# Node projection as split float32r matmuls, with a re-staged Vector pipeline, tile-path buffers moved onto the gather buffer, and an earlier edge scan in the block loop

A Trainium2 kernel in raw Bass, reviewed for correctness before it was run.

## The reference

~~~python
import numpy as np
import jax
import jax.numpy as jnp
def _softmax(x, axis=-1):
    return jax.nn.softmax(x, axis=axis)
def _gelu(x):
    return jax.nn.gelu(x, approximate=True)
def _silu(x):
    return jax.nn.silu(x)
def _sigmoid(x):
    return jax.nn.sigmoid(x)
def _layernorm(x, axis=-1, eps=1e-05):
    m = jnp.mean(x, axis=axis, keepdims=True)
    v = jnp.var(x, axis=axis, keepdims=True)
    return (x - m) / jnp.sqrt(v + eps)
def _scatter_add(tgt, idx, src, axis=0):
    return tgt.at[idx].add(src)
def _segment_sum(src, seg, n):
    return jax.ops.segment_sum(src, seg, n)
kernel_name = 'mk_gnn_resnorm_d1_gnn_r8_062f89'
def setup_inputs(seed: int=0):
    np.random.seed(seed)
    _w = jnp.asarray
    def _rec_inputs():
        import jax
        import jax.numpy as jnp
        _gk = jax.random.key(seed)
        x = -0.0003713 + 1 * jax.random.normal(jax.random.fold_in(_gk, 1), (12500, 256), jnp.float32)
        src = jax.random.randint(jax.random.fold_in(_gk, 2), (200000,), 0, 12500, jnp.int32)
        dst = jax.random.randint(jax.random.fold_in(_gk, 3), (200000,), 0, 12500, jnp.int32)
        _o = jnp.argsort(dst, stable=True)
        src = src[_o]
        dst = dst[_o]
        return (x, src, dst)
    x, src, dst = _rec_inputs()
    def _L0_gnn_setup():
        import jax, jax.numpy as jnp
        import numpy as np
        N_NODES = 6250
        N_EDGES = 50000
        D_IN = 256
        EMBED = 256
        HEADS = 8
        HEAD_DIM = EMBED // HEADS
        def mish(x):
            return x * jnp.tanh(jax.nn.softplus(x))
        key = jax.random.key(seed)
        ks = jax.random.split(key, 8)
        nodes = jax.random.normal(ks[0], (N_NODES, D_IN), dtype=jnp.float32)
        senders = jax.random.randint(ks[1], (N_EDGES,), 0, N_NODES, dtype=jnp.int32)
        receivers = jax.random.randint(ks[2], (N_EDGES,), 0, N_NODES, dtype=jnp.int32)
        s = 1.0 / np.sqrt(D_IN)
        Wi = jax.random.normal(ks[3], (D_IN, HEADS, HEAD_DIM), dtype=jnp.float32) * s
        bi = jnp.zeros((HEADS, HEAD_DIM), dtype=jnp.float32)
        Wj = jax.random.normal(ks[4], (D_IN, HEADS, HEAD_DIM), dtype=jnp.float32) * s
        bj = jnp.zeros((HEADS, HEAD_DIM), dtype=jnp.float32)
        a_w = jax.random.normal(ks[5], (HEAD_DIM,), dtype=jnp.float32) / np.sqrt(HEAD_DIM)
        a_b = jnp.zeros((), dtype=jnp.float32)
        return {'nodes': nodes, 'senders': senders, 'receivers': receivers, 'Wi': Wi, 'bi': bi, 'Wj': Wj, 'bj': bj, 'a_w': a_w, 'a_b': a_b}
    _L0_gnn_all = _L0_gnn_setup()
    _L0_gnn_in = {k: v for k, v in _L0_gnn_all.items() if k in ('Wi', 'bi', 'Wj', 'bj', 'a_w', 'a_b')}
    del _L0_gnn_all
    return {'x': x, 'src': src, 'dst': dst, 'L0_gnn_Wi': _L0_gnn_in['Wi'], 'L0_gnn_bi': _L0_gnn_in['bi'], 'L0_gnn_Wj': _L0_gnn_in['Wj'], 'L0_gnn_bj': _L0_gnn_in['bj'], 'L0_gnn_a_w': _L0_gnn_in['a_w'], 'L0_gnn_a_b': _L0_gnn_in['a_b']}
def reference(x, src, dst, L0_gnn_Wi, L0_gnn_bi, L0_gnn_Wj, L0_gnn_bj, L0_gnn_a_w, L0_gnn_a_b):
    import jax
    import jax.numpy as jnp
    def _L0_gnn_ref(nodes, senders, receivers, Wi, bi, Wj, bj, a_w, a_b):
        import jax, jax.numpy as jnp
        import numpy as np
        N_NODES = 6250
        N_EDGES = 50000
        D_IN = 256
        EMBED = 256
        HEADS = 8
        HEAD_DIM = EMBED // HEADS
        def mish(x):
            return x * jnp.tanh(jax.nn.softplus(x))
        n = nodes.shape[0]
        sent = jnp.einsum('ed,dhk->ehk', nodes[senders], Wi) + bi
        recv = jnp.einsum('ed,dhk->ehk', nodes[receivers], Wj) + bj
        x = mish(sent + recv)
        logits = jnp.einsum('ehk,k->eh', x, a_w) + a_b
        maxs = jax.ops.segment_max(logits, receivers, num_segments=n)
        unnorm = jnp.exp(logits - maxs[receivers])
        denom = jax.ops.segment_sum(unnorm, receivers, num_segments=n)
        weights = unnorm / denom[receivers]
        messages = sent * weights[:, :, None]
        out = jax.ops.segment_sum(messages, receivers, num_segments=n)
        return out.reshape(n, -1)
    x = _layernorm(x + _L0_gnn_ref(x, src, dst, L0_gnn_Wi, L0_gnn_bi, L0_gnn_Wj, L0_gnn_bj, L0_gnn_a_w, L0_gnn_a_b), axis=-1)
    return x
_drawn_inputs = setup_inputs
def setup_inputs(seed=0):
    import zlib
    import numpy as np
    out = dict(_drawn_inputs(seed))
    spreads = {'L0_gnn_bi': (0.0, 0.1), 'L0_gnn_bj': (0.0, 0.735)}
    factors = {}
    for name, (base, spread) in spreads.items():
        noise = np.random.default_rng([zlib.crc32(name.encode()), seed]).standard_normal(out[name].shape)
        drawn = base * np.exp(spread * noise) if base else spread * noise
        out[name] = jnp.asarray(drawn.astype(out[name].dtype))
    for name, factor in factors.items():
        out[name] = (out[name] * factor).astype(out[name].dtype)
    return out
~~~

## The kernel before

This version passed the check below.

Parts that the change does not touch are left out, as marked.

~~~python
from contextlib import ExitStack
import concourse.bass as bass
from concourse import mybir
F32 = mybir.dt.float32
F32R = mybir.dt.float32r
I32 = mybir.dt.int32
ALU = mybir.AluOpType
ACT = mybir.ActivationFunctionType
P = 128
D = 256
HEADS = 8
HD = D // HEADS
TILES = 18
GROUP = 3
GROUPS = TILES // GROUP
COLS = GROUP * P
BLOCK_EDGES = TILES * P
FRAME = TILES + 2
ROW = D + HEADS
XBUFS = 4
BATCH = 3
BIG = 1.0e30
STEP = 2.0 ** 90
NO_NODE = 1 << 14
E_MAX = 1.0e9
EPS = 1e-5
# ... lines 27 to 56 left out
def gnn_program(nc, x, src, dst, wi, bi, wj, bj, aw, ab, out):
# ... lines 58 to 63 left out
    s_dram = nc.dram_tensor("sent_rows", [blocks * P, D], F32).ap()
    r_dram = nc.dram_tensor("received_rows", [blocks * P, 2 * D], F32).ap()
    srcp = nc.dram_tensor("src_padded", [n_edges + BLOCK_EDGES], I32).ap()
    dstp = nc.dram_tensor("dst_padded", [edge_tiles * P + BLOCK_EDGES], I32).ap()
    state = nc.dram_tensor("node_states", [(blocks + 1) * P, ROW + HEADS], F32).ap()
    ptr_dram = nc.dram_tensor("row_starts", [bounds], I32).ap()
    ctx = ExitStack()
    with ctx:
        def sb(name, shape, dt=F32):
            return ctx.enter_context(nc.sbuf_tensor(name, shape, dt))
        def sem(name):
            return ctx.enter_context(nc.semaphore(name))
# ... lines 76 to 87 left out
        bound_i = sb("bound_i", [P, 1], I32)
        bound = sb("bound", [P, 1])
        before = sb("before", [P, edge_tiles])
        n_tiles_before = sb("n_tiles_before", [P, 1])
        at_tile = sb("at_tile", [P, 1])
        at_tile_i = sb("at_tile_i", [P, 1], I32)
        edge_row = sb("edge_row", [P, P], I32)
        before_row = sb("before_row", [P, P])
        n_before = sb("n_before", [P, 1])
        starts_i = sb("starts_i", [P, 1], I32)
        starts = sb("starts", [1, bounds], I32)
        xt = sb("xt", [P, XBUFS, D])
        xT = sb("xT", [P, 2, 2, P])
        sr = sb("sr", [P, XBUFS, 2 * D])
        rhl = sb("rhl", [P, XBUFS, 2, D], F32R)
        src_i = sb("src_i", [P, 3, TILES], I32)
        dst_i = sb("dst_i", [P, 3, TILES], I32)
        s_buf = sb("s_buf", [P, 3, TILES, ROW])
        r_buf = sb("r_buf", [P, 3, 2, D], F32R)
        nbase = sb("nbase", [P, 3])
        dl = sb("dl", [P, 3, TILES])
        dlb = sb("dlb", [P, 3, TILES])
        sel = sb("sel", [P, 3, TILES, P])
        selT = sb("selT", [P, 2, COLS], F32R)
        e_buf = sb("e_buf", [P, 2, 2, COLS])
# ... lines 113 to 137 left out
        rs1 = sb("rs1", [P, 1])
        y_buf = sb("y_buf", [P, 3, D])
        drops = sb("drops", [P, 1])
        unfit = sb("unfit", [1, 4])
        runs = sb("runs", [1, blocks])
        plan = sb("plan", [1, 1], I32)
        aw_row = sb("aw_row", [P, HD])
        g_src = sb("g_src", [P, 1], I32)
        g_dst = sb("g_dst", [P, 1], I32)
        g_node = sb("g_node", [P, 1], I32)
        g_row = sb("g_row", [P, 1], I32)
        g_dstf = sb("g_dstf", [P, 1])
        g_sp = sb("g_sp", [P, ROW])
        g_r = sb("g_r", [P, 2 * D])
        g_old = sb("g_old", [P, ROW + HEADS])
        g_new = sb("g_new", [P, ROW + HEADS])
        g_like = sb("g_like", [P, P])
        g_pen = sb("g_pen", [P, P])
        g_logit0 = sb("g_logit0", [P, HEADS])
        g_logit = sb("g_logit", [P, HEADS])
        g_max = sb("g_max", [P, HEADS])
        g_drop = sb("g_drop", [P, HEADS])
        g_args = sb("g_args", [P, 2, HEADS])
        g_fade = sb("g_fade", [P, HEADS])
        h_flat = h_buf[:, :, :, :].rearrange("p a b c -> p (a b c)")
        g_z, g_e, g_h = (h_flat[:, n * D:(n + 1) * D] for n in range(3))
        g_masked = e_buf[:, :, :, :].rearrange("p a b c -> p (a b c)")[:, 0:HEADS * P].rearrange(
            "p (h e) -> p h e", e=P)
        sel_flat = sel[:, :, :, :].rearrange("p a b c -> p (a b c)")
        edge_here = sel_flat[:, 0:edge_tiles].bitcast(I32)
        edge_next = sel_flat[:, edge_tiles:2 * edge_tiles].bitcast(I32)
        above = sel_flat[:, 2 * edge_tiles:3 * edge_tiles]
        z_ps = ctx.enter_context(nc.psum_tensor("z_ps", [P, 2, 2, 512], F32))
        pm = ctx.enter_context(nc.psum_tensor("pm", [P, 4, 512], F32))
        selT_ps = pm[:, 0, 0:COLS]
        acc_ps = pm[:, 1, 0:ROW]
        lt_ps = pm[0:32 * GROUP, 2, 0:P]
# ... lines 175 to 187 left out
        s_pool_const = sem("s_pool_const")
        s_dve_const = sem("s_dve_const")
        s_firsts_f = sem("s_firsts_f")
        s_bc = sem("s_bc")
        s_at = sem("s_at")
        s_edge_row = sem("s_edge_row")
        s_starts_i = sem("s_starts_i")
        s_starts_d = sem("s_starts_d")
        s_starts = sem("s_starts")
        s_setup = sem("s_setup")
        s_xt = [sem(f"s_xt{a}") for a in range(XBUFS)]
        s_xtr = sem("s_xtr")
        s_xT = sem("s_xT")
        s_proj = sem("s_proj")
        s_sr = sem("s_sr")
        s_rhi = sem("s_rhi")
        s_rlo = sem("s_rlo")
        s_s_out = [sem(f"s_s_out{a}") for a in range(XBUFS)]
        s_r_out = [sem(f"s_r_out{a}") for a in range(XBUFS)]
        src_in = [sem(f"src_in{k}") for k in range(3)]
        dst_in = [sem(f"dst_in{k}") for k in range(3)]
        r_in = [sem(f"r_in{k}") for k in range(3)]
        x_in = [sem(f"x_in{k}") for k in range(3)]
        gathered = [[sem(f"gathered{k}_{g}") for g in range(GROUPS)] for k in range(3)]
        y_out = sem("y_out")
# ... lines 213 to 285 left out
        block = ctx.enter_context(nc.Block())
        def iterations(eng, body, first=-1, last=None, peeled=1):
            last = blocks + 3 if last is None else last
            turns = max((blocks - 2) // 3, peeled)
            for c in range(first, min(3 * peeled, last + 1)):
                body(Block_(0, c, blocks))
            if turns > peeled:
                with eng.Fori(peeled, turns) as u:
                    for c in range(3):
                        body(Block_(u, c, blocks, peeled))
            for c in range(3 * turns, last + 1):
                body(Block_(0, c, blocks))
        def projected_tiles(eng, body):
            turns = (blocks - 1) // XBUFS
            for a in range(XBUFS):
                body(0, a)
            if turns > 1:
                with eng.Fori(1, turns) as v:
                    for a in range(XBUFS):
                        body(v, a)
            for a in range(blocks - XBUFS * turns):
                body(turns, a)
        def past(v, a, n):
            return (XBUFS * v + a if isinstance(v, int) else XBUFS + a) >= n
        def stored(a):
            return 16 * -(-(blocks - a) // XBUFS)
        @block.sync
        def _(sp):
            sp.dma_start(firsts_i[0:1, :], dst.rearrange("(a e) -> a e", a=1)[:, 0:n_edges:P],
                         allow_slow_non_contiguous=True).then_inc(s_first, 16)
            for k in range(2):
                sp.dma_start(w_sb[:, k, 0:D], wi[k * P:(k + 1) * P, :]).then_inc(s_const, 16)
                sp.dma_start(w_sb[:, k, D:2 * D], wj[k * P:(k + 1) * P, :]).then_inc(s_const, 16)
            sp.dma_start(bias[:, 0:D], bi.broadcast_to([P, D])).then_inc(s_const, 16)
            sp.dma_start(bias[:, D:2 * D], bj.broadcast_to([P, D])).then_inc(s_const, 16)
            for g in range(P // HD):
                sp.dma_start(aw_sb[g * HD:(g + 1) * HD, :], aw).then_inc(s_const, 16)
            sp.dma_start(ab_sb[:, :], ab.broadcast_to([P, 1])).then_inc(s_const, 16)
            sp.dma_start(aw_row[:, :], aw.rearrange("c a -> a c").broadcast_to([P, HD])).then_inc(s_const, 16)
            sp.dma_start(srcp[0:n_edges], src).then_inc(s_pad, 16)
            sp.dma_start(dstp[0:n_edges], dst).then_inc(s_pad, 16)
# ... lines 327 to 439 left out
        def _(pool):
# ... lines 441 to 460 left out
            def store_s(v, a):
                pool.wait_ge(s_sr, v * XBUFS + (a + 1))
                pool.sem_inc(pool_passed, 1)
                pool.dma_start(s_dram[bass.ds(v * (XBUFS * P) + a * P, P), :],
                               sr[:, a, 0:D]).then_inc(s_s_out[a], 16)
            projected_tiles(pool, store_s)
            for a in range(XBUFS):
                pool.wait_ge(s_s_out[a], stored(a))
            def refine(before):
                def step(n):
                    pool.wait_ge(newton, before * 5 + n)
                    pool.sem_inc(pool_passed, 1)
                pool.wait_ge(rs0_done, before + 1)
                pool.sem_inc(pool_passed, 1)
                pool.tensor_scalar(nt[:, 0:1], mv[:, 1:2], EPS, None, ALU.add).then_inc(newton, 1)
                step(1)
                pool.tensor_tensor(nt[:, 1:2], nt[:, 0:1], rs0[:, :], ALU.mult).then_inc(newton, 1)
                step(2)
                pool.tensor_tensor(nt[:, 2:3], nt[:, 1:2], rs0[:, :], ALU.mult).then_inc(newton, 1)
                step(3)
                pool.tensor_scalar(nt[:, 3:4], nt[:, 2:3], -0.5, 1.5, ALU.mult, ALU.add).then_inc(newton, 1)
                step(4)
                pool.tensor_tensor(rs1[:, :], nt[:, 3:4], rs0[:, :], ALU.mult).then_inc(newton, 1)
            def blocks_path():
# ... lines 485 to 494 left out
                def penalties(b):
                    pool.wait_ge(ends_done, b.count(1, 1))
                    pool.sem_inc(pool_passed, 1)
                    if b.positive(1):
                        pool.wait_ge(carry_done, b.count(1))
                        pool.sem_inc(pool_passed, 1)
                    pool.tensor_tensor(penf[:, :, 1:P], dts[:, 1:2, 0:P - 1].broadcast_to([HEADS, 2, P - 1]),
                                       dts[:, ::-1, 1:P], ALU.subtract)
                    pool.tensor_tensor(penb[:, :, 0:P - 1], dts[:, :, 0:P - 1],
                                       dts[:, 0:1, 1:P].broadcast_to([HEADS, 2, P - 1]),
                                       ALU.subtract).then_inc(pens_done, 1)
                def body(j):
                    if j.exists:
                        pool.wait_ge(src_in[j.buf], j.uses(16))
# ... lines 509 to 537 left out
                    pool.sem_inc(g_tile_over, 1)
                with pool.Fori(0, blocks) as b:
                    refine(b)
            pool.wait_ge(s_plan, 1)
            plan_now = pool.value_load(plan[0:1, 0:1], min_val=0, max_val=1)
            with pool.If(plan_now == 0):
                blocks_path()
            with pool.Else():
                tiles_path()
        @block.scalar
        def _(act):
            act.preload_act_table_set("natural_log_exp_and_others")
            def project(v, a):
                act.wait_ge(s_xtr, v * XBUFS + (a + 1))
                if past(v, a, 2):
                    act.wait_ge(s_proj, v * XBUFS + (a - 1))
                act.activation(xT[:, a % 2].rearrange("p k n -> p (k n)"), z_ps[:, a % 2, 0, 0:2 * P],
                               ACT.Copy).then_inc(s_xT, 1)
                if past(v, a, 1):
                    split_hi(v, a - 1)
            def split_hi(v, a):
                act.wait_ge(s_sr, v * XBUFS + (a + 1))
                if past(v, a, XBUFS):
                    act.wait_ge(s_r_out[a % XBUFS], (v + a // XBUFS) * 16)
                act.activation(rhl[:, a % XBUFS, 0, :], sr[:, a % XBUFS, D:2 * D], ACT.Copy).then_inc(s_rhi, 1)
            projected_tiles(act, project)
            split_hi(0, blocks - 1)
            def blocks_path():
                def slot(i, g):
                    par = g % 2
                    if i.exists:
                        act.wait_ge(z_done, i.count(GROUPS, g + 1))
                        act.activation(e_buf[:, par], z_ps[:, par, :, 0:COLS], ACT.Exp).then_inc(exp_done, 1)
                    j, h = behind(i, g, 1)
                    if j.exists:
# ... lines 573 to 576 left out
                    if i.exists:
                        act.wait_ge(cut_done, i.count(GROUPS, g + 1))
                        act.activation(e_buf[:, par], e_buf[:, par], ACT.Square, bias=1.0).then_inc(sq_done, 1)
                    b = i.shift(-1)
                    if g == GROUPS - 1 and b.exists:
# ... lines 582 to 585 left out
                    if j.exists:
                        act.wait_ge(selT_tr, j.count(GROUPS, h + 1))
                        act.activation(selT[:, par, :], selT_ps, ACT.Copy).then_inc(selT_done, 1)
                    j, h = behind(i, g, 3)
                    if j.exists and h % BATCH == BATCH - 1:
# ... lines 591 to 593 left out
                        act.activation(
                            logit[:, j.buf, :, first:first + BATCH * GROUP].rearrange("p h (v t) -> p t v h", t=GROUP),
                            ltt_ps.rearrange("p (t q) -> p t q", t=GROUP)[:, :, 0:BATCH * HEADS].rearrange(
                                "p t (v h) -> p t v h", h=HEADS),
                            ACT.Identity, bias=ab_sb[:, 0:1]).then_inc(logit_done, 1)
                    b = i.shift(-1)
                    if b.exists and g == 1:
                        act.wait_ge(ends_tr, b.count(1, 1))
                        if b.positive(1):
                            act.wait_ge(pens_done, b.count(1))
                        act.activation(dts[:, :, :].rearrange("h a p -> h (a p)"), edge_first_ps,
                                       ACT.Copy).then_inc(ends_done, 1)
                    j, h = behind(i, g, 2)
                    if j.exists and h % BATCH == BATCH - 1:
                        w = h // BATCH
                        act.wait_ge(score_done, j.count(GROUPS, h + 1))
                        if j.positive(2, w):
                            act.wait_ge(ltt_done, j.count(2, w))
                        act.activation(lts[:, :], lt_ps, ACT.Copy).then_inc(lt_done, 1)
                    b = i.shift(-3)
                    if g == 2 and b.exists:
                        act.wait_ge(mv_done, b.count(1, 1))
                        act.activation(lnv[:, :], mv[:, 1:2], ACT.Ln, bias=eps_sb[:, 0:1]).then_inc(lnv_done, 1)
                    if i.exists:
                        act.wait_ge(sq_done, i.count(GROUPS, g + 1))
                        act.activation(e_buf[:, par], e_buf[:, par], ACT.Ln, bias=1.0).then_inc(ln_done, 1)
                    if g == 2 and b.exists:
                        act.wait_ge(lnv_done, b.count(1, 1))
                        act.activation(rs0[:, :], lnv[:, :], ACT.Exp, scale=-0.5).then_inc(rs0_done, 1)
                def body(i):
                    for g in range(GROUPS):
                        slot(i, g)
                iterations(act, body)
            def tiles_path():
                with act.Fori(0, edge_tiles) as t:
                    act.wait_ge(g_z_done, t + 1)
                    act.activation(g_e, g_z, ACT.Exp).then_inc(g_e_done, 1)
                    act.wait_ge(g_cut_done, t + 1)
                    act.activation(g_e, g_e, ACT.Square, bias=1.0).then_inc(g_q_step, 1)
                    act.wait_ge(g_q_step, t * 2 + 1)
                    act.activation(g_e, g_e, ACT.Ln, bias=1.0).then_inc(g_q_step, 1)
                    act.wait_ge(g_q_step, t * 2 + 2)
                    act.activation(g_e, g_e, ACT.Exp, scale=-1.0).then_inc(g_r_done, 1)
# ... lines 637 to 639 left out
                def finish(b):
                    act.wait_ge(mv_done, b + 1)
                    act.activation(lnv[:, :], mv[:, 1:2], ACT.Ln, bias=eps_sb[:, 0:1]).then_inc(lnv_done, 1)
                    act.wait_ge(lnv_done, b + 1)
                    act.activation(rs0[:, :], lnv[:, :], ACT.Exp, scale=-0.5).then_inc(rs0_done, 1)
# ... lines 645 to 650 left out
            with act.Else():
                tiles_path()
        @block.tensor
        def _(pe):
            pe.wait_ge(s_pool_const, 5)
            pe.wait_ge(s_firsts_f, 1)
            for c in range(0, edge_tiles, 512):
                m = min(512, edge_tiles - c)
                last = pe.matmul(pm[:, c // 512, 0:m], ones_row[0:1, :], firsts[0:1, c:c + m],
                                 start=True, stop=True)
            last.then_inc(s_bc, 1)
            def product(v, a):
                pe.wait_ge(s_xT, v * XBUFS + (a + 1))
                if past(v, a, 2):
                    pe.wait_ge(s_sr, v * XBUFS + (a - 1))
                for k in range(2):
                    last = pe.matmul(z_ps[:, a % 2, 1, :], xT[:, a % 2, k, :], w_sb[:, k, :], start=k == 0, stop=k == 1)
                last.then_inc(s_proj, 1)
            def project(v, a):
                pe.wait_ge(s_xt[a], v * 16 + 16)
                if past(v, a, 2):
                    pe.wait_ge(s_xT, v * XBUFS + (a - 1))
                for k in range(2):
                    last = pe.transpose(z_ps[:, a % 2, 0, k * P:(k + 1) * P], xt[:, a, k * P:(k + 1) * P], ident[:, :])
                last.then_inc(s_xtr, 1)
                if past(v, a, 1):
                    product(v, a - 1)
            pe.wait_ge(s_const, 16 * (8 + P // HD))
            projected_tiles(pe, project)
            product(0, blocks - 1)
            pe.wait_ge(s_setup, 1)
            pe.wait_ge(s_sr, blocks)
            pe.wait_ge(s_drops, 1)
            pe.matmul(pm[0:1, 3, 0:P], drops[:, 0:1], ident[:, :], start=True, stop=True).then_inc(s_drops_row, 1)
            def blocks_path():
                def slot(i, g):
                    par = g % 2
                    if i.exists:
                        k = i.buf
                        pe.wait_ge(selT_done, i.count(GROUPS, g + 1))
# ... lines 691 to 743 left out
                    if b.exists and g == 3:
                        pe.wait_ge(scan_done, b.count(1, 1))
                        pe.transpose(edge_first_ps[:, 0:P], fwd[:, :, TILES], ident[:, :])
                        pe.transpose(edge_first_ps[:, P:2 * P], bwd[:, :, 1], ident[:, :]).then_inc(scan_tr, 1)
                    if b.exists and g == 4:
                        pe.wait_ge(carry_done, b.count(1, 1))
                        for n in range(2):
                            last = pe.matmul(carry_ps[:, n * HEADS:(n + 1) * HEADS], carry[:, n, :],
# ... lines 752 to 754 left out
                    if j.exists:
# ... lines 756 to 761 left out
                        last.then_inc(out_done, 1)
                def body(i):
                    for g in range(GROUPS):
                        slot(i, g)
                iterations(pe, body)
            def tiles_path():
                with pe.Fori(0, edge_tiles) as t:
# ... lines 769 to 776 left out
                    pe.wait_ge(g_msg_done, t + 1)
                    pe.matmul(g_sum_ps, g_like[:, :], g_sp[:, :], start=True, stop=True).then_inc(g_sum_done, 1)
            pe.wait_ge(s_plan, 1)
            plan_now = pe.value_load(plan[0:1, 0:1], min_val=0, max_val=1)
# ... lines 781 to 785 left out
        def _(dve):
            dve.memset(score_w[:, :, :, :], 0.0).then_inc(s_dve_const, 1)
            dve.memset(pen[:, :, :], 0.0).then_inc(s_dve_const, 1)
            dve.memset(eps_sb[:, :], EPS).then_inc(s_dve_const, 1)
            dve.memset(carry[:, :, :], -BIG).then_inc(s_dve_const, 1)
            dve.memset(penf[:, :, :], 0.0).then_inc(s_dve_const, 1)
            dve.memset(penb[:, :, :], 0.0).then_inc(s_dve_const, 1)
            for k in range(3):
                dve.memset(nbase[:, k:k + 1], -float(P * k)).then_inc(s_dve_const, 1)
# ... lines 795 to 806 left out
            dve.wait_ge(s_firsts_f, 3)
            dve.reduce_sum(n_tiles_before[:, :], before[:, :], mybir.AxisListType.X).then_inc(s_firsts_f, 1)
            dve.wait_ge(s_firsts_f, 4)
            dve.tensor_scalar(at_tile[:, :], n_tiles_before[:, :], -1.0, 0.0, ALU.add, ALU.max).then_inc(s_firsts_f, 1)
            dve.wait_ge(s_firsts_f, 5)
            dve.tensor_copy(at_tile_i[:, :], at_tile[:, :]).then_inc(s_at, 1)
# ... lines 813 to 820 left out
            dve.reduce_sum(n_before[0:bounds, :], before_row[0:bounds, :], mybir.AxisListType.X).then_inc(s_firsts_f, 1)
            dve.wait_ge(s_firsts_f, 7)
            dve.scalar_tensor_tensor(starts_i[0:bounds, :], at_tile[0:bounds, :], float(P), n_before[0:bounds, :],
                                     ALU.mult, ALU.add).then_inc(s_starts_i, 1)
            dve.wait_ge(s_const, 16 * (8 + P // HD))
            for hf in range(2):
                for q in range(P // HD):
                    for v in range(BATCH):
                        at = v * HEADS + hf * (P // HD) + q
                        last = dve.tensor_scalar(score_w[q * HD:(q + 1) * HD, v, hf, at:at + 1],
                                                 aw_sb[q * HD:(q + 1) * HD, :], -2.0, None, ALU.mult)
            last.then_inc(s_setup, 1)
            def project(v, a):
                dve.wait_ge(s_proj, v * XBUFS + (a + 1))
                if past(v, a, XBUFS):
                    dve.wait_ge(s_s_out[a], v * 16)
                dve.tensor_tensor(sr[:, a, :], z_ps[:, a % 2, 1, :], bias[:, :], ALU.add).then_inc(s_sr, 1)
                if past(v, a, 1):
                    split_lo(v, a - 1)
            def split_lo(v, a):
                dve.wait_ge(s_rhi, v * XBUFS + (a + 1))
                dve.tensor_tensor(rhl[:, a % XBUFS, 1, :], sr[:, a % XBUFS, D:2 * D],
                                  rhl[:, a % XBUFS, 0, :].bitcast(F32), ALU.subtract).then_inc(s_rlo, 1)
            projected_tiles(dve, project)
            split_lo(0, blocks - 1)
            def scale_rows(k, before):
                dve.wait_ge(newton, before * 5 + 5)
                dve.tensor_scalar(y_buf[:, k, :], yx[:, :], mv[:, 0:1], rs1[:, 0:1], ALU.subtract,
                                  ALU.mult).then_inc(y_done, 1)
            def blocks_path():
                def prep(j, part):
                    k = j.buf
                    if part == 0:
                        dve.wait_ge(dst_in[k], j.uses(16))
                        dve.tensor_scalar(dl[:, k, :], dst_i[:, k, :], nbase[:, k:k + 1], None,
                                          ALU.add).then_inc(prep_step, 1)
                        dve.memset(logit[:, k, :, 0:FRAME:FRAME - 1], -BIG)
                    elif part == 1:
                        dve.wait_ge(prep_step, j.count(3, 1))
                        dve.tensor_scalar(dlb[:, k, :], dl[:, k, :], STEP, None, ALU.mult).then_inc(prep_step, 1)
                        dve.tensor_scalar(nbase[:, k:k + 1], nbase[:, k:k + 1], -3.0 * P, None,
                                          ALU.add).then_inc(prep_step, 1)
                    else:
                        dve.wait_ge(prep_step, j.count(3, 3))
                        dve.tensor_tensor(
                            pen[:, k, 0:HEADS * FRAME].rearrange("p (h f) -> p h f", f=FRAME)[:, :, 2:TILES + 1],
                            dlb[:, k, None, 0:TILES - 1].broadcast_to([P, HEADS, TILES - 1]),
                            dlb[:, k, None, 1:TILES].broadcast_to([P, HEADS, TILES - 1]),
                            ALU.subtract).then_inc(prepped, 1)
                def scans(k):
                    dve.tensor_tensor_scan(fwd[:, :, :].rearrange("p h f -> p (h f)"), pen[:, k, 0:HEADS * FRAME],
# ... lines 872 to 875 left out
                def slot(i, g):
# ... lines 877 to 890 left out
                    if g == 1 and third.exists:
                        dve.wait_ge(yx_done, third.count(1, 1))
                        dve.bn_stats(stats[:, :], yx[:, :]).then_inc(stats_done, 1)
                    if g == 0 and coming.exists:
                        prep(coming, 0)
                    if g == 0 and i.shift(-4).exists:
                        dve.wait_ge(y_free, i.shift(-4).count(1, 1))
                        scale_rows(i.shift(-4).buf, i.shift(-4).count(1))
                    if g == 4 and before.exists:
                        dve.wait_ge(carry_tr, before.count(1, 1))
                        dve.tensor_copy(logit[:, before.buf, :, 0:FRAME:FRAME - 1].rearrange("p h a -> p a h"),
                                        carry_ps.rearrange("p (a h) -> p a h", a=2)).then_inc(carry_in, 1)
                    j, h = behind(i, g, -5)
                    if j.exists:
                        old = j.shift(-3)
                        dve.wait_ge(prep_step, j.count(3, 1))
                        if old.exists:
                            dve.wait_ge(out_done, old.count(GROUPS, h + 1))
                        dve.tensor_tensor(
                            sel[:, j.buf, GROUP * h:GROUP * (h + 1), :],
                            node_col[:, None, :].broadcast_to([P, GROUP, P]),
                            dl[:, j.buf, GROUP * h:GROUP * (h + 1), None].broadcast_to([P, GROUP, P]),
                            ALU.is_equal).then_inc(sel_done, 1)
                    if g == 1 and coming.exists:
                        prep(coming, 1)
                    if before.exists and g == 2:
                        dve.wait_ge(logit_done, before.count(2, 2))
                        scans(before.buf).then_inc(scan_done, 1)
                    if before.exists and g == 3:
                        dve.wait_ge(scan_tr, before.count(1, 1))
                        dve.wait_ge(pens_done, before.count(1, 1))
                        dve.tensor_tensor_scan(tf[:, :], penf[:, 0, :], edge_first_ps[:, 0:P], -BIG, ALU.add, ALU.max)
                        dve.tensor_tensor_scan(tb[:, ::-1], penb[:, 0, ::-1], edge_first_ps[:, P:2 * P][:, ::-1], -BIG,
                                               ALU.add, ALU.max).then_inc(tscan_done, 1)
                    if before.exists and g == 4:
                        dve.wait_ge(carry_in, before.count(1, 1))
                        scans(before.buf).then_inc(rescan_done, 1)
                    b = i.shift(-2)
                    if g == GROUPS - 1 and b.exists:
                        dve.wait_ge(out_done, b.count(GROUPS, GROUPS))
                        dve.tensor_scalar(den[:, :], acc_ps[:, D:ROW], 1e-30, None, ALU.max).then_inc(den_done, 1)
                    j, h = behind(i, g, 11)
                    if j.exists:
                        dve.wait_ge(p_done, j.count(1, 1))
                        rows = s_buf[:, j.buf, GROUP * h:GROUP * (h + 1), :]
                        sent = rows[:, :, 0:D].rearrange("p j (h c) -> p j h c", h=HEADS)
                        dve.tensor_tensor(sent, sent, rows[:, :, D:ROW][:, :, :, None].broadcast_to([P, GROUP, HEADS, HD]),
                                          ALU.mult).then_inc(msg_done, 1)
                    if before.exists and g == 3:
                        dve.wait_ge(tscan_done, before.count(1, 1))
                        dve.tensor_tensor(carry[:, 0, 1:P], tf[:, 0:P - 1], penf[:, 1, 1:P], ALU.add)
                        dve.tensor_tensor(carry[:, 1, 0:P - 1], tb[:, 1:P], penb[:, 1, 0:P - 1],
                                          ALU.add).then_inc(carry_done, 1)
                    if before.exists and g == 4:
                        dve.wait_ge(rescan_done, before.count(1, 1))
                        dve.tensor_tensor(top[:, :, :], fwd[:, :, 1:TILES + 1], bwd[:, :, 1:TILES + 1],
                                          ALU.max).then_inc(top_done, 1)
                    if g == 1 and coming.exists:
                        prep(coming, 2)
                    if g == 0 and third.exists:
                        dve.wait_ge(acc_read, third.count(1, 1))
                        dve.wait_ge(x_in[third.buf], third.uses(16))
                        if third.positive(1):
                            dve.wait_ge(y_done, third.count(1))
                        dve.tensor_tensor(yx[:, :], y[:, :], x_buf[:, third.buf, :], ALU.add).then_inc(yx_done, 1)
                    if g == GROUPS - 1 and b.exists:
                        dve.wait_ge(den_done, b.count(1, 1))
                        dve.reciprocal(rden[:, :], den[:, :]).then_inc(rden_done, 1)
                        dve.wait_ge(rden_done, b.count(1, 1))
                        dve.tensor_tensor(y[:, :].rearrange("p (h c) -> p h c", h=HEADS),
                                          acc_ps[:, 0:D].rearrange("p (h c) -> p h c", h=HEADS),
                                          rden[:, :, None].broadcast_to([P, HEADS, HD]), ALU.mult).then_inc(acc_read, 1)
                    if before.exists and g == 4:
                        dve.wait_ge(top_done, before.count(1, 1))
                        dve.tensor_tensor(diff[:, :, :], logit[:, before.buf, :, 1:TILES + 1], top[:, :, :],
                                          ALU.subtract).then_inc(diff_done, 1)
                    if g == 1 and third.exists:
                        dve.wait_ge(stats_done, third.count(1, 1))
                        dve.sem_inc(dve_passed, 1)
                        dve.bn_aggr(mv[:, :], stats[:, :]).then_inc(mv_done, 1)
                def body(i):
                    for g in range(GROUPS):
                        slot(i, g)
                iterations(dve, body, last=blocks + 4, peeled=2)
            def tiles_path():
                dve.memset(g_old[:, 0:ROW], 0.0)
                dve.memset(g_old[:, ROW:ROW + HEADS], -BIG).then_inc(g_first_made, 1)
                with dve.Fori(0, edge_tiles) as t:
                    def step(n):
# ... lines 980 to 984 left out
                    dve.wait_ge(g_gathered, t * 48 + 48)
                    dve.tensor_tensor(g_h, g_r[:, 0:D], g_r[:, D:2 * D], ALU.add).then_inc(g_step, 1)
                    step(1)
                    dve.tensor_tensor(g_z, g_h, g_sp[:, 0:D], ALU.add).then_inc(g_z_done, 1)
                    dve.wait_ge(g_dst_all, t + 1)
                    dve.tensor_scalar(g_like[:, :], g_dst_ps, g_dstf[:, 0:1], None, ALU.is_equal).then_inc(g_step, 1)
                    step(2)
                    dve.tensor_scalar(g_pen[:, :], g_like[:, :], -1.0, BIG, ALU.add, ALU.mult).then_inc(g_step, 1)
                    dve.wait_ge(g_e_done, t + 1)
                    dve.tensor_scalar(g_e, g_e, E_MAX, None, ALU.min).then_inc(g_cut_done, 1)
                    dve.wait_ge(g_r_done, t + 1)
                    dve.scalar_tensor_tensor(g_h, g_e, 0.5, g_z, ALU.subtract, ALU.mult).then_inc(g_step, 1)
                    step(4)
                    by_head = g_h.rearrange("p (h c) -> p h c", h=HEADS)
# ... lines 999 to 1003 left out
                    dve.tensor_scalar(g_logit[:, :], g_logit0[:, :], -2.0, ab_sb[:, 0:1], ALU.mult,
                                      ALU.add).then_inc(g_logit_done, 1)
                    dve.wait_ge(g_logit_all, t + 1)
                    step(3)
# ... lines 1008 to 1016 left out
                    new_max = g_new[:, ROW:ROW + HEADS]
                    dve.tensor_tensor(new_max, g_max[:, :], old_max, ALU.max).then_inc(g_step, 1)
                    step(9)
                    dve.tensor_tensor(g_drop[:, :], old_max, new_max, ALU.subtract).then_inc(g_step, 1)
                    dve.tensor_tensor(g_args[:, 0, :], g_logit[:, :], new_max, ALU.subtract)
                    step(10)
                    dve.tensor_scalar(g_args[:, 1, :], g_drop[:, :], -100.0, None, ALU.max).then_inc(g_args_done, 1)
                    dve.wait_ge(g_p_done, t + 1)
                    sent = g_sp[:, 0:D].rearrange("p (h c) -> p h c", h=HEADS)
                    dve.tensor_tensor(sent, sent, g_sp[:, D:ROW, None].broadcast_to([P, HEADS, HD]),
                                      ALU.mult).then_inc(g_msg_done, 1)
                    dve.tensor_tensor(g_old[:, 0:D].rearrange("p (h c) -> p h c", h=HEADS),
                                      g_old[:, 0:D].rearrange("p (h c) -> p h c", h=HEADS),
                                      g_fade[:, :, None].broadcast_to([P, HEADS, HD]), ALU.mult)
                    dve.tensor_tensor(g_old[:, D:ROW], g_old[:, D:ROW], g_fade[:, :], ALU.mult).then_inc(g_step, 1)
                    step(11)
                    dve.wait_ge(g_sum_done, t + 1)
# ... lines 1034 to 1071 left out
_INS = ['x', 'src', 'dst', 'L0_gnn_Wi', 'L0_gnn_bi', 'L0_gnn_Wj', 'L0_gnn_bj', 'L0_gnn_a_w', 'L0_gnn_a_b']
_SHAPES = {'L0_gnn_Wi': (D, D), 'L0_gnn_bi': (1, D), 'L0_gnn_Wj': (D, D), 'L0_gnn_bj': (1, D),
           'L0_gnn_a_w': (HD, 1), 'L0_gnn_a_b': (1, 1)}
def kernel(**inputs):
# ... lines 1076 to 1081 left out
    for name in _INS:
# ... lines 1083 to 1085 left out
        args.append(nc.dram_tensor(f"in_{name}_dram", a.shape, _mybir.dt.from_np(a.dtype), kind="ExternalInput").ap())
    shape = arrays["in_x_dram"].shape
    args.append(nc.dram_tensor("out_0_dram", shape, F32, kind="ExternalOutput").ap())
# ... lines 1089 to 1092 left out
~~~

## The change

The projection of node features through the two weight matrices moves from fp32 matmuls to float32r. Weights and transposed features are each split into a rounded high part and a remainder, and three products (high·high, high·low, low·high) add up in PSUM at close to fp32 accuracy. ScalarE makes the high parts and VectorE the low parts, so VectorE's bias add and received-row split are re-staged one tile later and the projection loop peels two turns. To pay for the new buffers, the fallback path's row buffers become views of `s_buf`; in the block loop the cross-partition scan and its carry are issued earlier in their slot.

~~~diff
--- before.py
+++ after.py
@@ -96,9 +96,10 @@
         n_before = sb("n_before", [P, 1])
         starts_i = sb("starts_i", [P, 1], I32)
         starts = sb("starts", [1, bounds], I32)
         xt = sb("xt", [P, XBUFS, D])
-        xT = sb("xT", [P, 2, 2, P])
+        w_part = sb("w_part", [P, 2, 2, 2 * D], F32R)
+        xT_part = sb("xT_part", [P, 2, 2, 2, P], F32R)
         sr = sb("sr", [P, XBUFS, 2 * D])
         rhl = sb("rhl", [P, XBUFS, 2, D], F32R)
         src_i = sb("src_i", [P, 3, TILES], I32)
         dst_i = sb("dst_i", [P, 3, TILES], I32)
@@ -146,20 +147,21 @@
         g_dst = sb("g_dst", [P, 1], I32)
         g_node = sb("g_node", [P, 1], I32)
         g_row = sb("g_row", [P, 1], I32)
         g_dstf = sb("g_dstf", [P, 1])
-        g_sp = sb("g_sp", [P, ROW])
-        g_r = sb("g_r", [P, 2 * D])
-        g_old = sb("g_old", [P, ROW + HEADS])
-        g_new = sb("g_new", [P, ROW + HEADS])
         g_like = sb("g_like", [P, P])
         g_pen = sb("g_pen", [P, P])
         g_logit0 = sb("g_logit0", [P, HEADS])
         g_logit = sb("g_logit", [P, HEADS])
         g_max = sb("g_max", [P, HEADS])
         g_drop = sb("g_drop", [P, HEADS])
         g_args = sb("g_args", [P, 2, HEADS])
         g_fade = sb("g_fade", [P, HEADS])
+        s_flat = s_buf[:, :, :, :].rearrange("p a b c -> p (a b c)")
+        g_sp = s_flat[:, 0:ROW]
+        g_r = s_flat[:, 2 * D:4 * D]
+        g_old = s_flat[:, 4 * D:4 * D + ROW + HEADS]
+        g_new = s_flat[:, 6 * D:6 * D + ROW + HEADS]
         h_flat = h_buf[:, :, :, :].rearrange("p a b c -> p (a b c)")
         g_z, g_e, g_h = (h_flat[:, n * D:(n + 1) * D] for n in range(3))
         g_masked = e_buf[:, :, :, :].rearrange("p a b c -> p (a b c)")[:, 0:HEADS * P].rearrange(
             "p (h e) -> p h e", e=P)
@@ -196,9 +198,12 @@
         s_starts = sem("s_starts")
         s_setup = sem("s_setup")
         s_xt = [sem(f"s_xt{a}") for a in range(XBUFS)]
         s_xtr = sem("s_xtr")
-        s_xT = sem("s_xT")
+        s_whi = sem("s_whi")
+        s_wlo = sem("s_wlo")
+        s_xhi = sem("s_xhi")
+        s_xlo = sem("s_xlo")
         s_proj = sem("s_proj")
         s_sr = sem("s_sr")
         s_rhi = sem("s_rhi")
         s_rlo = sem("s_rlo")
@@ -296,18 +301,20 @@
             for c in range(3 * turns, last + 1):
                 body(Block_(0, c, blocks))
         def projected_tiles(eng, body):
             turns = (blocks - 1) // XBUFS
-            for a in range(XBUFS):
-                body(0, a)
-            if turns > 1:
-                with eng.Fori(1, turns) as v:
+            assert turns >= 2
+            for v in range(2):
+                for a in range(XBUFS):
+                    body(v, a)
+            if turns > 2:
+                with eng.Fori(2, turns) as v:
                     for a in range(XBUFS):
                         body(v, a)
             for a in range(blocks - XBUFS * turns):
                 body(turns, a)
         def past(v, a, n):
-            return (XBUFS * v + a if isinstance(v, int) else XBUFS + a) >= n
+            return (XBUFS * v + a if isinstance(v, int) else 2 * XBUFS + a) >= n
         def stored(a):
             return 16 * -(-(blocks - a) // XBUFS)
         @block.sync
         def _(sp):
@@ -546,14 +553,16 @@
                 tiles_path()
         @block.scalar
         def _(act):
             act.preload_act_table_set("natural_log_exp_and_others")
+            act.wait_ge(s_const, 16 * (8 + P // HD))
+            act.activation(w_part[:, 0], w_sb[:, :, :], ACT.Copy).then_inc(s_whi, 1)
             def project(v, a):
                 act.wait_ge(s_xtr, v * XBUFS + (a + 1))
                 if past(v, a, 2):
                     act.wait_ge(s_proj, v * XBUFS + (a - 1))
-                act.activation(xT[:, a % 2].rearrange("p k n -> p (k n)"), z_ps[:, a % 2, 0, 0:2 * P],
-                               ACT.Copy).then_inc(s_xT, 1)
+                act.activation(xT_part[:, a % 2, 0].rearrange("p k n -> p (k n)"), z_ps[:, a % 2, 0, 0:2 * P],
+                               ACT.Copy).then_inc(s_xhi, 1)
                 if past(v, a, 1):
                     split_hi(v, a - 1)
             def split_hi(v, a):
                 act.wait_ge(s_sr, v * XBUFS + (a + 1))
@@ -659,24 +668,26 @@
                 last = pe.matmul(pm[:, c // 512, 0:m], ones_row[0:1, :], firsts[0:1, c:c + m],
                                  start=True, stop=True)
             last.then_inc(s_bc, 1)
             def product(v, a):
-                pe.wait_ge(s_xT, v * XBUFS + (a + 1))
+                pe.wait_ge(s_xlo, v * XBUFS + (a + 1))
                 if past(v, a, 2):
                     pe.wait_ge(s_sr, v * XBUFS + (a - 1))
-                for k in range(2):
-                    last = pe.matmul(z_ps[:, a % 2, 1, :], xT[:, a % 2, k, :], w_sb[:, k, :], start=k == 0, stop=k == 1)
+                terms = [(xp, wp, k) for xp, wp in ((0, 0), (0, 1), (1, 0)) for k in range(2)]
+                for n, (xp, wp, k) in enumerate(terms):
+                    last = pe.matmul(z_ps[:, a % 2, 1, :], xT_part[:, a % 2, xp, k, :], w_part[:, wp, k, :],
+                                     start=n == 0, stop=n == len(terms) - 1)
                 last.then_inc(s_proj, 1)
             def project(v, a):
                 pe.wait_ge(s_xt[a], v * 16 + 16)
                 if past(v, a, 2):
-                    pe.wait_ge(s_xT, v * XBUFS + (a - 1))
+                    pe.wait_ge(s_xlo, v * XBUFS + (a - 1))
                 for k in range(2):
                     last = pe.transpose(z_ps[:, a % 2, 0, k * P:(k + 1) * P], xt[:, a, k * P:(k + 1) * P], ident[:, :])
                 last.then_inc(s_xtr, 1)
                 if past(v, a, 1):
                     product(v, a - 1)
-            pe.wait_ge(s_const, 16 * (8 + P // HD))
+            pe.wait_ge(s_wlo, 1)
             projected_tiles(pe, project)
             product(0, blocks - 1)
             pe.wait_ge(s_setup, 1)
             pe.wait_ge(s_sr, blocks)
@@ -829,20 +840,31 @@
                         at = v * HEADS + hf * (P // HD) + q
                         last = dve.tensor_scalar(score_w[q * HD:(q + 1) * HD, v, hf, at:at + 1],
                                                  aw_sb[q * HD:(q + 1) * HD, :], -2.0, None, ALU.mult)
             last.then_inc(s_setup, 1)
+            dve.wait_ge(s_whi, 1)
+            dve.tensor_tensor(w_part[:, 1], w_sb[:, :, :], w_part[:, 0].bitcast(F32), ALU.subtract).then_inc(s_wlo, 1)
             def project(v, a):
+                dve.wait_ge(s_xhi, v * XBUFS + (a + 1))
+                dve.tensor_tensor(xT_part[:, a % 2, 1].rearrange("p k n -> p (k n)"), z_ps[:, a % 2, 0, 0:2 * P],
+                                  xT_part[:, a % 2, 0].rearrange("p k n -> p (k n)").bitcast(F32),
+                                  ALU.subtract).then_inc(s_xlo, 1)
+                if past(v, a, 2):
+                    split_lo(v, a - 2)
+                if past(v, a, 1):
+                    add_bias(v, a - 1)
+            def add_bias(v, a):
                 dve.wait_ge(s_proj, v * XBUFS + (a + 1))
                 if past(v, a, XBUFS):
-                    dve.wait_ge(s_s_out[a], v * 16)
-                dve.tensor_tensor(sr[:, a, :], z_ps[:, a % 2, 1, :], bias[:, :], ALU.add).then_inc(s_sr, 1)
-                if past(v, a, 1):
-                    split_lo(v, a - 1)
+                    dve.wait_ge(s_s_out[a % XBUFS], (v + a // XBUFS) * 16)
+                dve.tensor_tensor(sr[:, a % XBUFS, :], z_ps[:, a % 2, 1, :], bias[:, :], ALU.add).then_inc(s_sr, 1)
             def split_lo(v, a):
                 dve.wait_ge(s_rhi, v * XBUFS + (a + 1))
                 dve.tensor_tensor(rhl[:, a % XBUFS, 1, :], sr[:, a % XBUFS, D:2 * D],
                                   rhl[:, a % XBUFS, 0, :].bitcast(F32), ALU.subtract).then_inc(s_rlo, 1)
             projected_tiles(dve, project)
+            split_lo(0, blocks - 2)
+            add_bias(0, blocks - 1)
             split_lo(0, blocks - 1)
             def scale_rows(k, before):
                 dve.wait_ge(newton, before * 5 + 5)
                 dve.tensor_scalar(y_buf[:, k, :], yx[:, :], mv[:, 0:1], rs1[:, 0:1], ALU.subtract,
@@ -899,8 +921,14 @@
                     if g == 4 and before.exists:
                         dve.wait_ge(carry_tr, before.count(1, 1))
                         dve.tensor_copy(logit[:, before.buf, :, 0:FRAME:FRAME - 1].rearrange("p h a -> p a h"),
                                         carry_ps.rearrange("p (a h) -> p a h", a=2)).then_inc(carry_in, 1)
+                    if before.exists and g == 3:
+                        dve.wait_ge(scan_tr, before.count(1, 1))
+                        dve.wait_ge(pens_done, before.count(1, 1))
+                        dve.tensor_tensor_scan(tf[:, :], penf[:, 0, :], edge_first_ps[:, 0:P], -BIG, ALU.add, ALU.max)
+                        dve.tensor_tensor_scan(tb[:, ::-1], penb[:, 0, ::-1], edge_first_ps[:, P:2 * P][:, ::-1], -BIG,
+                                               ALU.add, ALU.max).then_inc(tscan_done, 1)
                     j, h = behind(i, g, -5)
                     if j.exists:
                         old = j.shift(-3)
                         dve.wait_ge(prep_step, j.count(3, 1))
@@ -916,13 +944,12 @@
                     if before.exists and g == 2:
                         dve.wait_ge(logit_done, before.count(2, 2))
                         scans(before.buf).then_inc(scan_done, 1)
                     if before.exists and g == 3:
-                        dve.wait_ge(scan_tr, before.count(1, 1))
-                        dve.wait_ge(pens_done, before.count(1, 1))
-                        dve.tensor_tensor_scan(tf[:, :], penf[:, 0, :], edge_first_ps[:, 0:P], -BIG, ALU.add, ALU.max)
-                        dve.tensor_tensor_scan(tb[:, ::-1], penb[:, 0, ::-1], edge_first_ps[:, P:2 * P][:, ::-1], -BIG,
-                                               ALU.add, ALU.max).then_inc(tscan_done, 1)
+                        dve.wait_ge(tscan_done, before.count(1, 1))
+                        dve.tensor_tensor(carry[:, 0, 1:P], tf[:, 0:P - 1], penf[:, 1, 1:P], ALU.add)
+                        dve.tensor_tensor(carry[:, 1, 0:P - 1], tb[:, 1:P], penb[:, 1, 0:P - 1],
+                                          ALU.add).then_inc(carry_done, 1)
                     if before.exists and g == 4:
                         dve.wait_ge(carry_in, before.count(1, 1))
                         scans(before.buf).then_inc(rescan_done, 1)
                     b = i.shift(-2)
@@ -935,13 +962,8 @@
                         rows = s_buf[:, j.buf, GROUP * h:GROUP * (h + 1), :]
                         sent = rows[:, :, 0:D].rearrange("p j (h c) -> p j h c", h=HEADS)
                         dve.tensor_tensor(sent, sent, rows[:, :, D:ROW][:, :, :, None].broadcast_to([P, GROUP, HEADS, HD]),
                                           ALU.mult).then_inc(msg_done, 1)
-                    if before.exists and g == 3:
-                        dve.wait_ge(tscan_done, before.count(1, 1))
-                        dve.tensor_tensor(carry[:, 0, 1:P], tf[:, 0:P - 1], penf[:, 1, 1:P], ALU.add)
-                        dve.tensor_tensor(carry[:, 1, 0:P - 1], tb[:, 1:P], penb[:, 1, 0:P - 1],
-                                          ALU.add).then_inc(carry_done, 1)
                     if before.exists and g == 4:
                         dve.wait_ge(rescan_done, before.count(1, 1))
                         dve.tensor_tensor(top[:, :, :], fwd[:, :, 1:TILES + 1], bwd[:, :, 1:TILES + 1],
                                           ALU.max).then_inc(top_done, 1)
~~~

## The check

The check is the build for the chip, then a run in the instruction-level simulator with its race detector on. The run must end, and the outputs must be finite and agree with the reference within bounds. The ways it can end:

A. it passes
B. a data race: two accesses to the same memory (SBUF, PSUM or DRAM) that nothing orders, a PSUM bank conflict among them
C. a semaphore race: a wait that different increments can meet, or an increment or clear that is not ordered with a wait and can change what the wait sees
D. deadlock or hang: instructions wait on each other for ever, whether the build finds the cycle, the simulator stops, or the run times out
E. NaN or inf turns up in an output or on the way
F. wrong values: finite, but they differ from the reference by more than the check allows
G. a read of memory that was never written or still holds another tile's data, or an access out of bounds
H. the build refuses the kernel: no space, an operand or instruction that the hardware rules do not allow, or a check of the builder such as low-precision accumulation
I. the chip stops the program with an error

## The review, before the run

Sizes: 12500 nodes give `blocks` = 98 and `turns` = 24. The loop runs tiles 0–7 peeled, 8–95 in `Fori(2, 24)`, and 96–97 as `body(24, 0..1)`.

**Order of the projection.** Call the steps for tile n T (transpose), H (high part), L (low part), M (product), A (bias add), S (`split_hi`) and Q (`split_lo`).
- PE runs T(n), M(n-1).
- ACT runs H(n), S(n-1).
- DVE runs L(n), Q(n-2), A(n-1).

T(n) waits for L(n-2). H(n) waits for T(n) and M(n-2). L(n) waits for H(n). M(n-1) waits for L(n-1) and A(n-3). S(n-1) waits for A(n-1). Q(n-2) waits for S(n-2), which ACT issues before H(n). Every edge points to work already issued, so there is no cycle. Q(n) still needs `xt` of tile n+2, as before, so the unseen store loop meets no stricter dependency.

**`xT_part`.**
- H(n) overwrites the high half after `s_proj` ≥ n-1. That product had waited on `s_xlo`, so L(n-2)'s read is covered too.
- L(n) overwrites the low half after `s_xhi`, which follows the same `s_proj` wait.

**PSUM.** `z_ps` has four whole banks. In the transpose bank, ACT reads, DVE reads after `s_xhi`, and PE rewrites after `pe.wait_ge(s_xlo, v * XBUFS + (a - 1))`. In the product bank, PE rewrites after `s_sr` ≥ n-1 and DVE reads after `s_proj`. No two engines overlap in a bank. The six matmuls carry one `start` and one `stop`, with no other group in that bank between them. The later wait on `s_sr` ≥ 98 also covers L(97) by DVE program order.

**`sr` and `rhl`.** A(n+4) follows Q(n) on DVE, and Q(n) waited for `s_rhi`. The store wait is `(v + a // XBUFS) * 16` on slot `a % XBUFS`. For a = -1 this means slot 3 and 16(v-1), which is right. Tile 97 waits slot 1 for 24·16; tiles 1, 5, …, 93 make 24 stores. `split_hi` still guards `rhl` with `s_r_out`.

**Peeling.** At v = 1, a = -1, `past(…, 4)` is 3 ≥ 4, false. At v ≥ 2 it is 7 ≥ 4, true. This is why two turns are peeled. The tail Q(96), A(97), Q(97) matches M(97) and S(97).

**Weights.** `s_const` receives 4+2+4+1+1 = 12 DMAs, matching 16·12. PE's `s_wlo` wait implies `s_whi` and `s_const`. DVE reaches the `s_whi` wait after its setup, which visibly uses PE only for `s_bc`, issued earlier.

**Operands.** Shapes agree: [P,2,512] for weights, [P,256] for features. L takes one PSUM input. The float32r output and `.bitcast(F32)` follow the existing `rhl` pattern. Output is 512 fp32, one bank.

**Numerics.** Only low·low is dropped, of second order in the rounding. The accumulator stays fp32.

**Aliases.** The views 0:264, 512:1024, 1024:1296 and 1536:1808 are disjoint inside 14256 columns. The shown `g_*` uses are in `tiles_path`, the alternative to the path that gathers into `s_buf`. A block averages about 2048 edges against 2304, so the block path should run.

**Block-loop move.** The scan now precedes `sel`, which is five groups ahead. `selT` has two buffers, so its transpose cannot need that `sel` in the same slot; `scan_tr` and `pens_done` therefore do not wait on it. `carry_done` now comes before the message multiply, which has its own `msg_done`. The scan and carry only move earlier and keep their explicit waits, so later users remain ordered.

**Least trusted: SBUF space.** 12288 bytes come in and 7328 go out, a net 4960 per partition. The visible tensors suggest roughly 190 KB against about 208 KiB, but some allocations are not shown. Next is an unseen wait that relied on `carry_done` following the message multiply.

A 86%, B 4%, C 1%, D 2%, E 0.5%, F 2%, G 0.5%, H 3.5%, I 0.5%.

Forecast: A.

## The result

The version passed the check.

## An earlier try

An earlier version of this change failed with a data race:

~~~text
RaceCondition: Single-core race (core 0)
WRITE(sr) without proper synchronization with prior op READ(sr) that updates s_s_out3 to 16, but this WRITE only waited on s_s_out3 >= 0. The prior op is SDMA packets on SWDGE queue 0 (qPoolDynamic) engines 0,1,2,3,4,5,6,7,8,9,10,11,12,13,14,15 (#6 on engine 0).
Prior Instruction I-757 :  PL DMACopy out=[dt.float32@sent_rows_set+98304:[[256, 128], [1, 256]]] in=[dt.float32@sr_set+1536:[[2048, 128], [1, 256]]] queue=qPoolDynamic mode=Copy oob_is_err=True cce_op=AluOpType.bypass single_packet=False ant_dge_precooked=False  update:S[s_s_out3]+=16
Current Instruction I-4870 : DVE TensorTensor wait:S[s_proj]>=R[DVE_tmp_4859] out=[dt.float32@sr_set+1536:[[2048, 128], [1, 512]]] in=[dt.float32@z_ps_set+1536:[[2048, 128], [1, 512]], dt.float32@bias_set:[[512, 128], [1, 512]]] op=AluOpType.add  update:S[s_sr]++1
~~~

From that version to this one:

~~~diff
--- before.py
+++ after.py
@@ -296,28 +296,30 @@
                 body(Block_(0, c, blocks))
             if turns > peeled:
                 with eng.Fori(peeled, turns) as u:
                     for c in range(3):
                         body(Block_(u, c, blocks, peeled))
             for c in range(3 * turns, last + 1):
                 body(Block_(0, c, blocks))
         def projected_tiles(eng, body):
             turns = (blocks - 1) // XBUFS
-            for a in range(XBUFS):
-                body(0, a)
-            if turns > 1:
-                with eng.Fori(1, turns) as v:
+            assert turns >= 2
+            for v in range(2):
+                for a in range(XBUFS):
+                    body(v, a)
+            if turns > 2:
+                with eng.Fori(2, turns) as v:
                     for a in range(XBUFS):
                         body(v, a)
             for a in range(blocks - XBUFS * turns):
                 body(turns, a)
         def past(v, a, n):
-            return (XBUFS * v + a if isinstance(v, int) else XBUFS + a) >= n
+            return (XBUFS * v + a if isinstance(v, int) else 2 * XBUFS + a) >= n
         def stored(a):
             return 16 * -(-(blocks - a) // XBUFS)
         @block.sync
         def _(sp):
             sp.dma_start(firsts_i[0:1, :], dst.rearrange("(a e) -> a e", a=1)[:, 0:n_edges:P],
                          allow_slow_non_contiguous=True).then_inc(s_first, 16)
             for k in range(2):
                 sp.dma_start(w_sb[:, k, 0:D], wi[k * P:(k + 1) * P, :]).then_inc(s_const, 16)
                 sp.dma_start(w_sb[:, k, D:2 * D], wj[k * P:(k + 1) * P, :]).then_inc(s_const, 16)
~~~

## Which parts matter

Each of these was run through the same check:

- the change without its part at lines 678 to 845 (from `pe.wait_ge(s_const, 16 * (8 + P // HD))`) of the kernel before: deadlocked ("DeadlockException: Deadlock detected! / simulate(): machine quiescent with 25 timeline(s) still parked — deadlock: /   core 0 I-1978: parked on SemWait { wait: SyncWait { sync_type: semaphore, id: 124, ant_name: Some("s_sr"), wait_mode: sem_ge_imm, wait_value: Some(1), wait_reg: None }, receive_overhead_ns: 8 }")
- the change without its part at lines 903 to 943 (from `j, h = behind(i, g, -5)`) of the kernel before: passed the check

## Why

**The `sr` ring.** The earlier try decides this place. VectorE now adds the bias one tile late, so `add_bias(v, a - 1)` runs with its a = -1 at the head of each turn after the first and writes slot 3. Whether the store wait is emitted at all is settled at build time by `past`.

With one peeled turn, `past` gave XBUFS + a = 3 for the rolled loop, and 3 >= 4 is false. That one answer served every trip. At v = 1 the tile is 4·1 − 1 = 3, the first use of slot 3, so no wait is needed. At v = 2 the tile is 7, which overwrites the slot that tile 3's store may still be reading.

The message agrees. `sent_rows_set+98304` is row 98304/256 = 384, which is tile 3. `sr_set+1536` is slot 3, and the write "only waited on s_s_out3 >= 0".

The passing version peels two turns and uses `2 * XBUFS + a`, giving 7 >= 4, so each rolled trip waits. The amount is `(v + a // XBUFS) * 16`, which is 16(v − 1) at a = −1, and 16 at v = 2. The printed diff between the two versions contains nothing else.

The old amount `v * 16` would also have been wrong at a = −1. It asks for the store of the very tile about to be written, and that store waits on `s_sr` from this write (not run).

**The low halves and `s_xlo`.** In PE's code, `project(0, 1)` transposes tile 1 and then calls `product(0, 0)`, which first waits `s_xlo` >= 1 and last increments `s_proj`. In the run without lines 678 to 845, VectorE keeps its old `project`: wait `s_proj` >= 1, then add and increment `s_sr`. Nothing there increments `s_xlo`.

So PE stays at its wait, VectorE waits on PE, and the waiters on `s_sr` >= 1 wait on VectorE. ACT's `split_hi(0, 0)` and Pool's `store_s(0, 0)` both make that wait. The message does not say which one I-1978 is.

**`xT_part` and PSUM.** The high half of tile n is rewritten after `act.wait_ge(s_proj, v * XBUFS + (a - 1))`, that is, after product n − 2. The low half follows through `dve.wait_ge(s_xhi, v * XBUFS + (a + 1))`.

The transpose bank has two readers in turn, ACT and then VectorE. PE reuses it only after `pe.wait_ge(s_xlo, v * XBUFS + (a - 1))`. PE's program order already gives this: product n − 2, issued just before transpose n, waits for the same `s_xlo` count. With neither wait, PE could write while VectorE reads (not run). The Trainium skill's page "PSUM — Partial Sum Buffer" calls such an overlap in one bank and quadrant a collision.

The product bank is reused after `s_sr` >= n − 1. Six matmuls share it under one `start` and one `stop`.

**Weights.** ACT waits `s_const`, VectorE waits `s_whi`, and PE waits `s_wlo`, so both halves exist before the first product.

**Tail.** With 98 blocks, the add for tile 97 waits 24·16 on slot 1. Tiles 1, 5, …, 93 make 24 stores.

**The block-loop move.** The run without lines 903 to 943 also passed, so the result does not depend on the earlier scan.

**Not settled.** No printed run tells which branch the check took. A block averages 2048 edges against a limit of 2304, so the `s_flat` views of `tiles_path` were perhaps never executed.

In the kernel before, `past` also gave 3 >= 4 for `split_hi(v, a - 1)` at a = 0 in the rolled loop, so no `s_r_out` wait was emitted there. That version passed all the same, and the printed lines do not show what ordered it. Two peeled turns now emit that wait too.

## On a chip

The pass leaves open whether a chip rounds the float32r halves as the simulator does, on which the three-product accuracy rests; nothing shown states that rounding. It also leaves open the fallback path if the check's data never chose it, which the average edge count suggests and no printed run shows.

## The review in hindsight

The forecast was right. The deciding step is the peeling paragraph: "At v = 1, a = -1, `past(…, 4)` is 3 ≥ 4, false. At v ≥ 2 it is 7 ≥ 4, true. This is why two turns are peeled." That is exactly the difference between the earlier race and this version, worked out from the code alone. The wait amount at a = −1 was checked in the paragraph on `sr` and `rhl`.

One line is loose: "`split_hi` still guards `rhl` with `s_r_out`." It holds for the version reviewed. "Still" is too broad for the kernel before, where the rolled loop's `past` was false at a = −1, so no such wait was emitted in that loop for slot 3. Applying the same arithmetic to `split_hi` would have shown it.

The place named as least trusted, SBUF space, was accepted by the build. The second worry, a hidden dependence on where `carry_done` is raised, is closed for this check: it passes with the block-loop move and without it.

## What to carry to other kernels

When a stage is delayed by a tile inside a rolled loop, evaluate every build-time guard at the negative index it now receives. One answer serves all trips, so peel turns until that answer is right for each remaining trip. Check the wait amount at that index as well as whether the wait is emitted. When a wait moves to a new semaphore, confirm that the engine raising it is changed in the same step, or the waiter and whatever depends on it can park.
